# A change to a kernel

A Trainium2 kernel in raw Bass. Each change is traced through the code before it is run; then its result is given, and at the end why.

## The inputs

From the reference program:

~~~python
kernel_name = 'mk_early_fusion_d2_tok_img256_r4_790c99'
~~~

The reference program's inputs, by name, type and shape:

~~~text
x: float32 [64, 64, 64, 4]
txt: float32 [64, 32, 64]
L0_tok_W: float32 [128, 4]
L0_tok_b: float32 [128]
L0_attn_Win: float32 [64, 64]
L0_attn_bin_: float32 [64]
L0_attn_Wout: float32 [64, 64]
L0_attn_bout: float32 [64]
L0_attn_A: float32 [4, 64, 64]
L0_attn_Bm: float32 [4, 64, 64]
L0_attn_Cm: float32 [4, 64, 64]
L0_attn_Dm: float32 [4, 64, 64]
L0_ffn_gate_w: float32 [64, 16]
L0_ffn_gate_b: float32 [16]
L0_ffn_w1: float32 [16, 64, 128]
L0_ffn_b1: float32 [16, 128]
L0_ffn_w2: float32 [16, 128, 64]
L0_ffn_b2: float32 [16, 64]
L0_ffn_gamma: float32 [64]
L0_ffn_beta: float32 [64]
L1_attn_Wq: float32 [64, 512]
L1_attn_bq: float32 [512]
L1_attn_Wk: float32 [64, 512]
L1_attn_bk: float32 [512]
L1_attn_Wv: float32 [64, 512]
L1_attn_bv: float32 [512]
L1_attn_Wu: float32 [512, 64]
L1_attn_bu: float32 [64]
L1_ffn_U_i: float32 [64, 64]
L1_ffn_V_i: float32 [64, 64]
L1_ffn_b_i: float32 [64]
L1_ffn_U_f: float32 [64, 64]
L1_ffn_V_f: float32 [64, 64]
L1_ffn_b_f: float32 [64]
L1_ffn_U_c: float32 [64, 64]
L1_ffn_V_c: float32 [64, 64]
L1_ffn_b_c: float32 [64]
L1_ffn_U_o: float32 [64, 64]
L1_ffn_V_o: float32 [64, 64]
L1_ffn_b_o: float32 [64]
~~~

## The kernel

This version passes the check below. Parts that the changes do not touch are left out, as marked.

~~~python
from contextlib import ExitStack
import concourse.bass as bass
from concourse import mybir
F32 = mybir.dt.float32
F32R = mybir.dt.float32r
BF16 = mybir.dt.bfloat16
ALU = mybir.AluOpType
ACT = mybir.ActivationFunctionType
AX_X = mybir.AxisListType.X
def early_fusion(nc, x, txt, tok_W, tok_b, Win, bin_, Wout, bout, A, Bm, Cm, Dm,
                 gate_w, gate_b, w1, b1, w2, b2, gamma, beta,
                 Wq, bq, Wk, bk, Wv, bv, Wu, bu,
                 U_i, V_i, b_i, U_c, V_c, b_c, U_o, V_o, b_o, out):
    NB, TX, D, NF = x.shape
    TT = txt.shape[1]
    T = TX + TT
# ... lines 17 to 19 left out
    L = A.shape[0]
    HD = tok_W.shape[0]
    E, _, F = w1.shape
# ... lines 23 to 27 left out
    NC = NM // CH
# ... lines 29 to 34 left out
    GA = 16
# ... lines 36 to 38 left out
    with ExitStack() as ctx:
# ... lines 40 to 49 left out
        XC = sb("XC", [128, NM * D])
# ... lines 51 to 55 left out
        ident = sb("ident", [128, 128])
# ... lines 57 to 102 left out
        def S(name):
            if name not in sems:
                sems[name] = sem(name)
            return sems[name]
        PS = ctx.enter_context(nc.psum_tensor("PS", [128, 8, 512], F32))
# ... lines 108 to 120 left out
        Xcen, Xsqr, Xnrm = [t.rearrange("p (m d) -> p m d", d=D) for t in (bdf[0][:, 0:512], bdf[1][:, 0:512], Y1[:, 2560:3072])]
        XFc = XF.rearrange("p (c k a t) -> p c k a t", c=NC, a=2, t=128)
        AO = XD
        XA = BIG[:, 2048:2048 + TOK]
        XAb = XA.rearrange("p (b t) -> p b t", t=T)
# ... lines 126 to 131 left out
        XT = UTf[:, 2048:2560].rearrange("p (n x d) -> p n x d", n=2, x=4)
# ... lines 133 to 142 left out
        Ycen = XC[:, 2048:3072].rearrange("p (r m d) -> p r m d", r=2, d=D)
        Ysqr = Y2[:, 2048:3072].rearrange("p (r m d) -> p r m d", r=2, d=D)
# ... lines 145 to 160 left out
        def ln_dve(dve, p, src, ready, order=range(NC), between=None):
            def front(i, c):
# ... lines 163 to 167 left out
                dve.scalar_tensor_tensor(XC[:, c * 512:c * 512 + 512].rearrange("p (a d) -> p a d", d=D),
                                         st[:, 0, sc].unsqueeze(2).to_broadcast([128, CH, D]), -1.0 / D, src[:, sc, :],
                                         ALU.mult, ALU.add).then_inc(S("ln_c"), 1)
            def back(i, c):
                n = p * NC + i + 1
                sc = slice(c * CH, (c + 1) * CH)
                dve.wait_ge(S("ln_q"), n)
# ... lines 175 to 185 left out
        def ln_act(act, p, order=range(NC), between=None):
            for i, c in enumerate(order):
                act.wait_ge(S("ln_c"), p * NC + i + 1)
                act.activation(Y2[:, c * 512:c * 512 + 512], XC[:, c * 512:c * 512 + 512], ACT.Square).then_inc(S("ln_q"), 1)
# ... lines 190 to 200 left out
        def ln_no(j, r):
            return 2 * NC + 2 * j + r + 1
# ... lines 203 to 219 left out
        def xs_pe(pe, lnp, after):
            for c in range(NC):
# ... lines 222 to 224 left out
                for k in range(4):
                    last = pe.transpose(PS[:, 4 + c % 2, k * 128:k * 128 + 128],
                                        X[:, c * CH + 2 * k:c * CH + 2 * k + 2, :].rearrange("p m d -> p (m d)"), ident[:, :])
# ... lines 228 to 255 left out
        UNITS = []
        for r in range(NR):
            for g in range(NB // GA):
                for v in range(1 << r):
                    n = GA >> r
                    UNITS.append((r, r * (NB // GA) + g, GA * g + n * v, n, RB * (r + 1), v == 0, v == (1 << r) - 1))
        JOBS = [0]
        for un in UNITS:
            JOBS.append(JOBS[-1] + un[3] // 4)
        LAGS = ((1, 2, 2), (2, 3, 4), (2, 3, 4))
# ... lines 266 to 296 stand in the diff
            return g - LS0 if LS0 <= g < LS0 + XS else g - LS1 + XS if g >= LS1 else None
        def units_of(r):
            return [u for u in range(len(UNITS)) if min(UNITS[u][0], 1) == r]
        def begins(g):
            return g == 0 or g - 1 in AT
        def pair_ends(g):
            return g in AT or g == NPR - 1
        def shared(k):
            return 4 * k < XS
        def first_unit(G):
            return [un[1] for un in UNITS].index(G)
        def rows(un):
            return 128 if un[0] < 2 else un[4]
        def scores(un):
            return PS[:, 0:2, 0:un[3] * un[4]].rearrange("p a (b w) -> p a b w", w=un[4])
        def probs(u):
            un = UNITS[u]
            return Pb[u % 3][:, :, 0:un[3] * un[4]].rearrange("p a (b w) -> p a b w", w=un[4])
        def stat_a(u, k):
# ... lines 316 to 321 stand in the diff
            if u == us[0] and UNITS[u][0]:
                return ()
            r, G, v = UNITS[u][0], UNITS[u][1], u - first_unit(UNITS[u][1])
            if G + 1 >= NG or first_unit(G + 1) not in us:
                return ()
            return ((0, 1), (0, 1) if r == 1 and (v == 0) == (UNITS[first_unit(G + 1)][0] == 1) else (), ((), (0,), (1,), ())[v] if r == 2 else ())[r]
        block = ctx.enter_context(nc.Block())
# ... lines 329 to 403 left out
        def _(pool):
            done = {}
            def seq(ins, name):
                done[name] = done.get(name, 0) + 1
# ... lines 408 to 410 left out
            seq(pool.memset(ident[:, :], 0.0), "id0")
            seq(pool.affine_select(out=ident[:, :], in_=ident[:, :], compare_op=ALU.not_equal, fill=1.0,
                               base=0, pattern=[[-1, 128]], channel_multiplier=1), "ident")
# ... lines 414 to 421 left out
            seq(pool.tensor_copy(identb[:, :], ident[:, :]), "identb")
# ... lines 423 to 451 left out
            pool.wait_ge(S("ln_c"), NC)
# ... lines 453 to 458 left out
            pool.wait_ge(S("ln_c"), 2 * NC)
            pool.wait_ge(S("ld_moe"), 16 * 12)
            pool.tensor_tensor(H[:, :, :], H[:, :, :], bet[:, :].unsqueeze(1).to_broadcast([128, NM, D]), ALU.add).then_inc(S("hb"), 1)
            def settle(j, part):
                r = int(part[-1]) if part != "ga" else 0
                no = ln_no(j, r)
                dst = (Ygam, Ynrm)[r]
                if part[0:2] == "sq":
                    pool.wait_ge(S("ln_c"), no)
                    pool.tensor_tensor(Ysqr[:, r, :, :], Ycen[:, r, :, :], Ycen[:, r, :, :], ALU.mult).then_inc(S("ln_q"), 1)
                elif part[0:2] == "pw":
                    pool.wait_ge(S("ln_v"), no)
                    pool.tensor_tensor(st[:, 3, ln_part(r)], st[:, 2, ln_part(r)], mhalf[:, 0:CH], ALU.pow).then_inc(S("ln_r"), 1)
                elif part[0:2] == "mu":
                    pool.wait_ge(S("ln_r"), no)
                    pool.tensor_tensor(dst, Ycen[:, r, :, :], st[:, 3, ln_part(r)].unsqueeze(2).to_broadcast([128, CH, D]),
                                       ALU.mult).then_inc(S("ln_o"), 1)
                else:
                    pool.wait_ge(S("ln_o"), no)
                    pool.tensor_tensor(dst, dst, gam[:, :].unsqueeze(1).to_broadcast([128, CH, D]), ALU.mult).then_inc(S("f_g"), 1)
            def normed(c, part):
                if part == "sq":
                    pool.wait_ge(S("x_c"), c + 1)
                    pool.tensor_tensor(Xsqr, Xcen, Xcen, ALU.mult).then_inc(S("x_q"), 1)
                elif part == "pw":
                    pool.wait_ge(S("x_v"), c + 1)
                    pool.tensor_tensor(st[:, 3, x_part()], st[:, 2, x_part()], mhalf[:, 0:CH], ALU.pow).then_inc(S("x_r"), 1)
                else:
# ... lines 487 to 489 left out
                    pool.tensor_tensor(Xnrm, Xcen, st[:, 3, x_part()].unsqueeze(2).to_broadcast([128, CH, D]), ALU.mult).then_inc(S("x_o"), 1)
# ... lines 491 to 493 left out
                pool.wait_ge(S("m_z"), n - 3)
                pool.tensor_tensor(Rb[:, n % 4, :], XD[:, q * 512:(q + 1) * 512], GB[:, n % NS, :], ALU.mult).then_inc(S("m_xp"), 1)
            def attend(us):
                for u in span_of(us):
                    if u in us:
                        pool.wait_ge(S("a_rv"), u + 1)
                        pool.tensor_tensor(probs(u), probs(u), spread_a(u, 3), ALU.mult).then_inc(S("a_pn"), 1)
# ... lines 501 to 507 stand in the diff
                if begins(g) and g:
                    pool.wait_ge(S("a_z"), JOBS[units_of(AT.index(g - 1))[-1] + 1])
                if g >= POOLX and g < NPR:
                    end = min(a for a in AT[1:] + (NPR - 1,) if a >= g)
                    while ahead <= min(g + 3, end):
                        weigh(ahead)
                        ahead += 1
                for c, part in residual(g, "pw", "mu"):
                    if part == "pw" or c not in (4, 5):
                        normed(c, part)
                for j, part in settling(g, "pw0", "mu0", "ga", "pw1", "mu1"):
                    settle(j, part)
                if g in AT:
                    attend(units_of(AT.index(g)))
        @block.scalar
        def _(act):
# ... lines 524 to 527 left out
            def power(i):
                act.wait_ge(S("p_kry"), i + 1)
                nxt = (Am if i == 0 else (Am2 if i % 2 else Am))
                act.activation(nxt[:, 1, :, :], PS[0:D, 1, 0:L * D].rearrange("p (l m) -> p l m", l=L), ACT.Copy).then_inc(S("p_at"), 1)
# ... lines 532 to 545 left out
            with act.Fori(0, L) as l:
                act.activation(scr[:, :], mhalf[:, 0:1], ACT.Gelu)
                for w in range(NJ + 3):
# ... lines 549 to 552 left out
                    if 0 <= w - 1 < NJ:
# ... lines 554 to 556 left out
                        act.activation(Y2[:, sl], XC[:, sl], ACT.Square).then_inc(S("s_q"), 1)
# ... lines 558 to 599 left out
            def u_out(G, half, b=6):
                act.wait_ge(S("a_u"), 2 * G + half + 1)
                if G >= 2:
                    act.wait_ge(S("a_s"), first_unit(G - 1))
                act.activation(Ub[G % 2][:, :, 2 * half:2 * half + 2, :].rearrange("p b h i -> p h b i"),
                               PS[:, b:b + 2, :].rearrange("p h (b i) -> p h b i", i=RB), ACT.Copy).then_inc(S("u_ev0"), 1)
            def z_out(u, k0):
                r, G, b0, n, w = UNITS[u][0:5]
# ... lines 608 to 614 stand in the diff
                        act.wait_ge(S("a_o"), G - 1)
                    act.activation(Zs[G % 2][:, o + k:o + n:n // 4, :], PS[:, 4, :].rearrange("p (x c) -> p x c", x=4),
                                   ACT.Copy).then_inc(S("z_ev0"), 1)
            def o_out(u):
                R, G, b0 = UNITS[u][0:3]
                b0 = b0 // GA * GA
                act.wait_ge(S("a_o"), G + 1)
                act.activation(AO[:, :].rearrange("p (t b) -> p b t", b=NB)[:, b0:b0 + GA, RB * R:RB * R + RB],
                               PS[:, 6, :].rearrange("p (b i) -> p b i", i=RB), ACT.Identity, bias=bus[:, 0:1]).then_inc(S("o_ev"), 1)
            def p_out(u):
                W = rows(UNITS[u])
                act.wait_ge(S("a_t"), u + 1)
                if u >= 2:
                    act.wait_ge(S("a_z"), JOBS[u - 1])
                act.activation(PT[0:W, u % 2, :, :, :], PS[0:W, 2:4, :].rearrange("p a (x c) -> p a x c", x=4), ACT.Copy).then_inc(S("pt_ev"), 1)
# ... lines 630 to 635 stand in the diff
                        u_out(x + 1, 0)
                    if x - 2 in us:
                        z_out(x - 2, 0)
                    if x and x + 1 in us:
                        u_out(x + 1, 1)
                    if x not in us and x - 1 in us:
                        p_out(x - 1)
                    if x - 2 in us:
                        z_out(x - 2, 2)
                    if x in us:
                        expo(x)
                        if x - 1 in us:
                            p_out(x - 1)
                    if x - 2 in us:
# ... lines 650 to 669 stand in the diff
                    for c, part in in_unit(x - us[0], "c0"):
                        copy_x(c)
# ... lines 672 to 683 stand in the diff
                if shared(k):
                    act.activation(Tb[:, t % 2, :], PS[:, 4 + k % 2, G3 * s:G3 * (s + 1)], ACT.Tanh).then_inc(S("l_t"), 1)
                else:
                    act.activation(Tb[:, t % 2, 0:2 * HN], PS[:, 2 + gate_pair(k), 2 * HN * s:2 * HN * (s + 1)], ACT.Tanh).then_inc(S("l_t"), 1)
                    act.wait_ge(S("l_vo"), t - XS + 1)
                    act.activation(Tb[:, t % 2, 2 * HN:G3], PS[:, 6 + gate_pair(k), HN * s:HN * (s + 1)], ACT.Tanh).then_inc(S("l_to"), 1)
            def tanh_cell(t):
# ... lines 691 to 693 left out
            for g in range(NSLOT):
# ... lines 695 to 697 left out
                early = g < NPR and g % (E // 2) == 2 and g >= E // 2 and (g // (E // 2)) * (E // 2) - 1 not in AT
                if early:
                    product_out(g // (E // 2) - 1)
                n = g - 1 if g - 1 < NPR and not begins(g) else None
# ... lines 702 to 711 left out
                for c, part in residual(g, "c0", "sq"):
                    if part == "c0":
                        copy_x(c)
                    else:
                        squares_x(c)
                for j, part in settling(g, "sq0", "sq1", "t0", "t1"):
                    if part[0] == "t":
                        turned(j, int(part[1]))
                    else:
                        squares(j, int(part[2]))
                for G, half in EARLY.get(g, ()):
                    u_out(G, half, 4)
                if pair_ends(g) and g < NPR:
                    relu(g, 0)
                    if g == AT[0]:
                        u_out(1, 0, 4)
                        u_out(1, 1, 4)
                    product_out(g // (E // 2))
                if g == LS1:
                    o_out(len(UNITS) - 1)
                if g in AT:
                    act.wait_ge(S("gdw"), 16 * NC)
                    (attend0, attend)[AT.index(g)](units_of(AT.index(g)))
        @block.vector
        def _(dve):
            dve.wait_ge(S("ident"), 1)
            for h in range(2):
                dve.tensor_copy(ii[64 * h:64 * h + 64, :], ident[64 * h:64 * h + 64, 64 * h:64 * h + 64]).then_inc(S("ii"), 1)
# ... lines 740 to 743 left out
            def krylov(i):
# ... lines 745 to 748 left out
                if i < nsq:
                    nxt = Am2 if (i + 1) % 2 else Am
                    dve.tensor_copy(nxt[:, 0, :, :], PS[0:D, 2, 0:L * D].rearrange("p (l m) -> p l m", l=L)).then_inc(S("p_am"), 1)
# ... lines 752 to 759 left out
            def ready(c):
                if c in XFOLD:
                    dve.wait_ge(S("tokf"), (NF - 1) * (XFOLD.index(c) + 1))
# ... lines 763 to 767 left out
            pw = PS[:, 3, 0:L * T].rearrange("p (l t) -> p l t", l=L)
            dve.tensor_copy(WB[0:64, :, T // 2:T // 2 + T - 1], pw[0:64, :, 0:T - 1]).then_inc(S("p_wb"), 1)
            dve.tensor_copy(WB[64:128, :, T:T + T // 2 - 1], pw[64:128, :, 0:T // 2 - 1]).then_inc(S("p_wb"), 1)
# ... lines 771 to 887 left out
            def settle(j, k):
                def step(*ks):
                    return k in ks
                if step(0, 1, 2, 3):
                    q, odd = k // 2, k % 2
                    ps = PS[:, 7, :].rearrange("p (m a d) -> p m a d", a=2, d=D)[:, :, odd, :]
                    y = Ysum[:, q * QM:(q + 1) * QM, :]
                    if odd:
                        dve.wait_ge(S("mo_y"), 4 * j + k)
                        dve.tensor_tensor(y, ps, y, ALU.add).then_inc(S("mo_y"), 1)
                    else:
                        dve.wait_ge(S("mo_tp"), 2 * j + q + 1)
                        dve.tensor_tensor(y, ps, X[:, bass.ds(j * CH + q * QM, QM), :], ALU.add).then_inc(S("mo_y"), 1)
                if step(8):
                    dve.wait_ge(S("f_g"), j + 1)
                    h = H[:, bass.ds(j * CH, CH), :]
                    dve.tensor_tensor(h, h, Ygam, ALU.add).then_inc(S("f_h"), 1)
                    dve.wait_ge(S("f_h"), j + 1)
                r = 0 if k < 8 else 1
                src = H[:, bass.ds(j * CH, CH), :] if r else Ysum
                if step(4, 9):
                    if not r:
                        dve.wait_ge(S("mo_y"), 4 * j + 4)
                    dve.tensor_reduce(st[:, 0, ln_part(r)], src, AX_X, ALU.add).then_inc(S("ln_s"), 1)
                if step(5, 10):
                    dve.wait_ge(S("ln_s"), ln_no(j, r))
                    dve.scalar_tensor_tensor(Ycen[:, r, :, :], st[:, 0, ln_part(r)].unsqueeze(2).to_broadcast([128, CH, D]), -1.0 / D,
                                             src, ALU.mult, ALU.add).then_inc(S("ln_c"), 1)
                if step(6, 11):
                    dve.wait_ge(S("ln_q"), ln_no(j, r))
                    dve.tensor_reduce(st[:, 2, ln_part(r)], Ysqr[:, r, :, :], AX_X, ALU.add).then_inc(S("ln_v0"), 1)
                if step(7, 12):
                    dve.wait_ge(S("ln_v0"), ln_no(j, r))
                    dve.tensor_scalar(st[:, 2, ln_part(r)], st[:, 2, ln_part(r)], 1.0 / D, EPS, ALU.mult, ALU.add).then_inc(S("ln_v"), 1)
                if step(13, 14):
                    a = k - 13
                    r = slice(64 * a, 64 * a + 64)
                    dve.wait_ge(S("xs_h"), 2 * (NC + j) + a + 1)
                    dve.tensor_scalar(XAc[64:128, j, :, a, :, :], PS[r, 7, :].rearrange("p (k s b) -> p k s b", k=4, s=2),
                                      1.0, None, ALU.add).then_inc(S("xs_l"), 1)
# ... lines 928 to 932 left out
                dve.tensor_tensor(Rb[:, n % 4, :], XD[:, q * 512:(q + 1) * 512], GB[:, n % NS, :], ALU.mult).then_inc(S("m_x"), 1)
            def bias_in(c):
                dve.wait_ge(S("b2x"), c + 1)
                xc = X[:, c * CH:(c + 1) * CH, :]
                dve.tensor_tensor(xc, PS[:, gate_bank(c), :].rearrange("p (m d) -> p m d", d=D), xc, ALU.add).then_inc(S("b2a"), 1)
            def z_out(u, k0):
                r, G, b0, n, w = UNITS[u][0:5]
# ... lines 940 to 946 stand in the diff
                        dve.wait_ge(S("a_o"), G - 1)
                    dve.tensor_copy(Zs[G % 2][:, o + k:o + n:n // 4, :], PS[:, 5, :].rearrange("p (x c) -> p x c", x=4)).then_inc(S("z_ev1"), 1)
            def total(u):
                dve.wait_ge(S("a_e"), u + 1)
                dve.tensor_reduce(stat_a(u, 1), probs(u), AX_X, ALU.add).then_inc(S("a_sm"), 1)
                dve.wait_ge(S("a_sm"), u + 1)
                if UNITS[u][0] == 0:
# ... lines 954 to 964 left out
            def less_max(u):
                dve.wait_ge(S("a_s"), u + 1)
                dve.tensor_reduce(stat_a(u, 0), scores(UNITS[u]), AX_X, ALU.max).then_inc(S("a_mx"), 1)
                dve.wait_ge(S("a_mx"), u + 1)
                if u >= 3:
                    dve.wait_ge(S("a_t"), u - 2)
                dve.tensor_tensor(probs(u), scores(UNITS[u]), spread_a(u, 0), ALU.subtract).then_inc(S("a_sub"), 1)
            def keys_out(u):
                W = rows(UNITS[u])
# ... lines 974 to 980 stand in the diff
                        masked(x)
                    if x == 1:
                        total(0)
                    if x == us[-1] + 2:
                        dve.wait_ge(S("a_z"), JOBS[us[-1]])
                        weigh(AT[0] + 1)
                        weigh(AT[0] + 2)
# ... lines 988 to 991 left out
                    if x - 2 in us:
                        z_out(x - 2, 2)
                    if x - 1 in us:
                        keys_out(x - 1)
                    if x in us and x:
                        total(x)
            def attend(us):
# ... lines 999 to 1014 stand in the diff
                hc = H[:, q * QM:(q + 1) * QM, :]
                if a == 0:
                    dve.wait_ge(S("ao_tp"), q + 1)
                else:
                    dve.wait_ge(S("a_h"), 2 * q + 1)
                dve.tensor_tensor(hc, ps[:, :, a, :], hc, ALU.add).then_inc(S("a_h"), 1)
            def norm(c, k):
# ... lines 1022 to 1025 left out
                if k == 1:
# ... lines 1027 to 1029 left out
                    dve.scalar_tensor_tensor(Xcen, st[:, 0, x_part()].unsqueeze(2).to_broadcast([128, CH, D]), -1.0 / D, h,
                                             ALU.mult, ALU.add).then_inc(S("x_c"), 1)
                if k == 2:
                    dve.wait_ge(S("x_q"), c + 1)
                    dve.tensor_reduce(st[:, 2, x_part()], Xsqr, AX_X, ALU.add).then_inc(S("x_v0"), 1)
                if k == 4:
                    dve.wait_ge(S("x_r"), c + 1)
                    dve.wait_ge(S("x_tp"), c)
                    dve.tensor_tensor(Xnrm, Xcen, st[:, 3, x_part()].unsqueeze(2).to_broadcast([128, CH, D]), ALU.mult).then_inc(S("x_o"), 1)
# ... lines 1039 to 1067 left out
            def residual_part(c, part):
                if part[0] in "rq":
                    att_residual(c, int(part[1]), "rq".index(part[0]))
                elif part == "ones":
                    dve.wait_ge(S("ao_tp"), 2 * c + 2)
                    dve.memset(XF[D:D + 1, c * CW:(c + 1) * CW], 1.0).then_inc(S("ones"), 1)
                elif part[0] == "n":
                    norm(c, int(part[1]))
                else:
                    copy_x(c)
# ... lines 1078 to 1080 left out
            for g in range(NSLOT):
                t = step_at(g)
                if begins(g) and g:
                    dve.wait_ge(S("a_z"), JOBS[units_of(AT.index(g - 1))[-1] + 1])
                if begins(g) and g < NPR:
# ... lines 1086 to 1094 left out
                if ahead <= g + 2 < NPR and not (g in AT or g + 1 in AT):
# ... lines 1096 to 1107 left out
                for c, part in residual(g, "r0", "q0", "r1", "q1", "n0", "n1", "ones", "n2", "n3", "mu", "c1"):
                    if part == "mu":
# ... lines 1110 to 1112 left out
                    residual_part(c, part)
                for j, part in settling(g, *["k%d" % k for k in range(15)]):
                    settle(j, int(part[1:]))
                if g in AT:
# ... lines 1117 to 1119 left out
                    (attend0, attend)[AT.index(g)](units_of(AT.index(g)))
            output(T // 4 - 1)
        @block.tensor
        def _(pe):
# ... lines 1124 to 1126 left out
            pe.wait_ge(S("ident"), 1)
            pe.wait_ge(S("ld_a"), 64)
            for l in range(L):
                last = pe.transpose(PS[0:D, 1, l * D:l * D + D], Am[:, 0, l, :], ident[0:D, 0:D])
# ... lines 1131 to 1156 left out
            for h in range(2):
                for a in range(3):
                    last = pe.transpose(PS[:, 6 + h, a * 128:a * 128 + 128], bds[:, 3 * h + a, :], ident[:, :])
                last.then_inc(S("p_bd"), 1)
            xk = halves(X)
            def normalised(j):
# ... lines 1163 to 1165 left out
                for k in range(KC):
                    mm = pe.transpose(PS[:, 4 + j % 2, k * 128:k * 128 + 128], xk[:, j * KC + k, :, :].rearrange("p h d -> p (h d)"), ident[:, :])
# ... lines 1168 to 1197 left out
            def feature_major(j):
                for k in range(KC):
                    mm = pe.transpose(PS[:, 4 + j % 2, k * 128:k * 128 + 128], UT[:, j * KC + k, :, :].rearrange("p h d -> p (h d)"), ident[:, :])
# ... lines 1201 to 1259 left out
            for k in range(3):
                for c in range(NP):
                    last = pe.transpose(PS[:, 6 + k // 2, (k % 2 * NP + c) * D:(k % 2 * NP + c + 1) * D],
                                        W3s[:, k, c * 128:(c + 1) * 128], ident[0:D, 0:D])
# ... lines 1264 to 1288 left out
            def gates_turn(c):
                if c >= 2:
                    pe.wait_ge(S("b2a"), c - 1)
                pe.transpose(PS[:, gate_bank(c), 0:128], G2[:, c, :, :].rearrange("p e m -> p (e m)"), ident[:, :]).then_inc(S("g_tp"), 1)
# ... lines 1293 to 1306 left out
            def borrow(*until):
                for name, n in lent[0]:
                    pe.wait_ge(S(name), n)
                lent[0] = until
            def sums_out(j, q):
                pe.wait_ge(S("m_mo"), 2 * j + q + 1)
                borrow(("mo_y", 4 * j + 2 * q + 2))
                for k in range(QM):
                    last = pe.transpose(PS[:, 7, k * 128:(k + 1) * 128], MO[:, q * 512 + k * 128:q * 512 + (k + 1) * 128], ident[:, :])
                last.then_inc(S("mo_tp"), 1)
            def norm_out(j):
                pe.wait_ge(S("ln_o"), ln_no(j, 1))
                borrow(("xs_h", 2 * (NC + j) + 2), ("xs_l", 2 * (NC + j) + 2))
                for k in range(4):
                    last = pe.transpose(PS[:, 7, k * 128:k * 128 + 128], Ynrm[:, 2 * k:2 * k + 2, :].rearrange("p m d -> p (m d)"), ident[:, :])
                last.then_inc(S("xs_tp"), 1)
            def att_out(c, h):
                q = 2 * c + h
                pe.wait_ge(S("o_ev"), 4 * (c // 2) + 4)
                borrow(("a_h", 2 * q + 2))
                for k in range(QM):
                    m = q * QM + k
                    mm = pe.transpose(PS[:, x_bank(c), k * 128:(k + 1) * 128], AO[:, m * 128:(m + 1) * 128], ident[:, :])
                mm.then_inc(S("ao_tp"), 1)
            def turn_x(c):
                pe.wait_ge(S("x_o"), c + 1)
                borrow(("x_f", c + 1), ("x_g", c + 1))
                for k in range(4):
                    mm = pe.transpose(PS[:, x_bank(c), k * 128:(k + 1) * 128],
                                      Xnrm[:, 2 * k:2 * k + 2, :].rearrange("p m d -> p (m d)"), ident[:, :])
                mm.then_inc(S("x_tp"), 1)
            def gates_x(k, gs):
                if 0 in gs:
                    pe.wait_ge(S("x_f"), k // 4 + 1)
                    pe.wait_ge(S("x_g"), k // 4 + 1)
                    pe.wait_ge(S("ones"), k // 4 + 1)
# ... lines 1343 to 1377 left out
            def out_tp(k):
# ... lines 1379 to 1381 left out
                for m in range(2):
                    for a in range(2):
                        for h in range(2):
                            r = slice(64 * h, 64 * h + 64)
                            o = slice(64 * a + HN * h, 64 * a + HN * h + HN)
                            mm = pe.matmul(PS[o, 4 + k % 2, m * D:(m + 1) * D], HB[r, 2 * m + a, :], ident[r, r], start=True, stop=True)
# ... lines 1388 to 1408 left out
            def queries(G, half, nU, nO, nX, b=6):
                r, b0 = G // (NB // GA), G % (NB // GA) * GA
                pe.wait_ge(S("u_ev0"), nU)
                if b == 6:
                    pe.wait_ge(S("o_ev"), nO)
                    pe.wait_ge(S("xt_ev"), nX)
                    borrow()
                pe.wait_ge(S("xs_h"), 2 * NC + 4 * r + 4)
                pe.wait_ge(S("xs_l"), 2 * NC + 4 * r + 4)
                for h in range(2):
                    p = slice(64 * h, 64 * h + 64)
                    mm = pe.matmul(PS[:, b + h, :], MMs[p, half, :, :].rearrange("p a d -> p (a d)"), XAb[p, b0:b0 + GA, RB * r:RB * r + RB],
                                   start=True, stop=True)
                mm.then_inc(S("a_u"), 1)
            def score(u):
                r, G, b0, n, w = UNITS[u][0:5]
                pe.wait_ge(S("u_ev0"), 2 * G + 2)
                if u:
                    pe.wait_ge(S("a_sub"), u)
                if r == 0:
                    for x in range(4):
                        for k in range(4):
                            for a in range(2):
                                p = slice(64 * a, 64 * a + 64)
                                mm = pe.matmul(PS[RB * k:RB * k + RB, a, x * 128:(x + 1) * 128], XAb[p, b0 + 4 * x + k, 0:RB],
# ... lines 1434 to 1436 left out
                for b in range(n):
                    for a in range(2):
                        p = slice(64 * a, 64 * a + 64)
                        pe.matmul(PS[:, a, b * w:(b + 1) * w], Ub[G % 2][p, b0 % GA + b, :, :].rearrange("p h i -> p (h i)"),
                                  XAb[p, b0 + b, 0:w], start=(b == 0), stop=False)
                for a in range(2):
                    mm = pe.matmul(scores(UNITS[u])[:, a, :, RB * r:RB * r + RB], identb[:, :],
                                   mask[:, :].unsqueeze(1).to_broadcast([128, n, RB]), start=False, stop=True)
                mm.then_inc(S("a_s"), 1)
            def turn_s(u):
                pe.wait_ge(S("st_ev"), u + 1)
                for a in range(2):
                    for x in range(4):
                        mm = pe.transpose(PS[:, a, x * 128:(x + 1) * 128], Pb[u % 3][:, a, x * 128:(x + 1) * 128], ident[:, :])
                mm.then_inc(S("a_s"), 1)
            def turn_p(u):
                W = rows(UNITS[u])
                pe.wait_ge(S("a_pn"), u + 1)
                if u:
                    pe.wait_ge(S("pt_ev"), u)
                for a in range(2):
                    for x in range(4):
                        mm = pe.transpose(PS[0:W, 2 + a, x * 128:(x + 1) * 128], Pb[u % 3][:, a, x * W:(x + 1) * W], ident[:, :])
# ... lines 1460 to 1472 stand in the diff
                r, _, b0, n, w = UNITS[u][0:5]
                pe.wait_ge(S("pt_ev"), u + 1)
# ... lines 1475 to 1494 stand in the diff
                                   start=(c < 2), stop=(c >= 2))
                mm.then_inc(S("a_o"), 1)
            def attend0(us):
                nU, nO, nX = 4, 0, 0
                for x in span_of(us):
                    if x == 0:
                        continue
# ... lines 1502 to 1505 left out
                    if x + 1 in us:
                        queries(x + 1, 0, nU, nO, nX)
                        nU += 1
# ... lines 1509 to 1517 left out
                    if x + 1 in us:
                        queries(x + 1, 1, nU, nO, nX)
                        nU += 1
                    if x not in us and x - 1 in us:
                        turn_p(x - 1)
                    if x - 2 in us:
                        gather(x - 2, 2)
                    if x - 1 in us:
                        if x in us:
                            turn_p(x - 1)
                        turn_keys(x - 1, nU)
                        nX += 1
                    if x - 2 in us:
                        project(x - 2, x - 2, nU)
                        nO += 1
# ... lines 1533 to 1557 stand in the diff
                        if x == us[0]:
                            sums_out(NC - 1, 1)
                        else:
                            norm_out(NC - 1)
                    for c, part in in_unit(x - us[0], "ao0", "ao1", "turn"):
                        pe.wait_ge(S("u_ev0"), nU)
                        pe.wait_ge(S("xt_ev"), nX)
                        if part == "turn":
# ... lines 1566 to 1568 left out
                borrow()
# ... lines 1570 to 1572 left out
            for g in range(NSLOT):
                t = step_at(g)
                if begins(g) and g:
                    U = units_of(AT.index(g - 1))[-1] + 1
                    G = UNITS[U - 1][1] + 1
                    pe.wait_ge(S("a_sub"), U)
                    pe.wait_ge(S("pt_ev"), U)
                    pe.wait_ge(S("xt_ev"), U)
                    pe.wait_ge(S("u_ev0"), 2 * G)
                if g == AT[0] + 3:
                    pe.wait_ge(S("z_ev0"), (JOBS[units_of(0)[-1] + 1] + 1) // 2)
                    pe.wait_ge(S("z_ev1"), JOBS[units_of(0)[-1] + 1] // 2)
                    pe.wait_ge(S("o_ev"), NB // GA)
# ... lines 1586 to 1593 stand in the diff
                        project(NG - 1, len(UNITS) - 1, 2 * NG)
                if g < NPR and g not in (AT[0] + 1, AT[0] + 2):
                    up(g)
                if 2 <= g < NPR and not begins(g) and not begins(g - 1):
                    down(g - 2)
                if t is not None and t % 4 >= 2 and 4 * (t // 4 + 1) < T and step_at(g + 4 - t % 4) is not None:
                    gates_x(t // 4 + 1, (0, 1) if t % 4 == 2 else (2,))
# ... lines 1601 to 1609 left out
                for c, part in residual(g, "ao0", "ao1", "turn"):
                    if part == "turn":
# ... lines 1612 to 1614 left out
                for j, part in settling(g, "s0", "s1", "out"):
# ... lines 1616 to 1619 left out
                for G, half in EARLY.get(g, ()):
                    if G == 4 and half == 0:
                        pe.wait_ge(S("l_t"), XS)
                        pe.wait_ge(S("l_out"), XS // 4 - 1)
                    queries(G, half, 2 * G + half, 0, 0, b=4)
                if g == AT[0]:
                    pe.wait_ge(S("m_h"), g)
                    score(0)
                    queries(1, 0, 2, 0, 0, b=4)
                    down(g - 1)
                    turn_s(0)
                    queries(1, 1, 3, 0, 0, b=4)
# ... lines 1632 to 1637 left out
                if g in AT:
# ... lines 1639 to 1641 left out
                    borrow()
                    (attend0, attend)[AT.index(g)](units_of(AT.index(g)))
# ... lines 1644 to 1668 left out
~~~

## The check

Each version is built for the chip and then run in the instruction-level simulator with its race detector on. The run must end, and the outputs must be finite and agree with the reference within bounds. A version can fail by a data race, a semaphore race, a deadlock, NaN or inf, wrong values, a read of memory that it has not written, or a refusal by the build. The simulator fills memory that was never written with NaN and refuses most reads of bytes that still belong to an earlier tile.

## Change 1, to the kernel above

~~~diff
--- before.py
+++ after.py
@@ -266,31 +266,36 @@
         def due(x, us, k):
             return [u for u in us if u + LAGS[UNITS[u][0]][k] == x and (k < 2 or UNITS[u][6])]
         TAIL_DVE = {0: (2, 3, 4, 5), 1: (6, 7), 2: (8, 9), 3: (10,), 4: (11, 12), 6: (13, 14)}
-        TAIL_POOL = {0: ("sq0",), 1: ("pw0", "mu0", "ga"), 2: ("sq1",), 4: ("pw1", "mu1")}
+        TAIL_POOL = {1: ("pw0", "mu0", "ga"), 4: ("pw1", "mu1")}
+        TAIL_ACT = {1: 0, 4: 1}
         EARLY = {46: ((0, 0),), 47: ((0, 1),), 91: ((4, 0),), 92: ((4, 1),), 93: ((5, 0),), 94: ((5, 1),)}
         NPR = NQ * E // 2
         AT = (3 * E - 1, NPR - 1)
-        LS0 = 3 * E + 11
+        LS0 = 3 * E + 10
         XS = T // 3
         LS1 = NPR + 1
         NSLOT = LS1 + T - XS
         POOLX = NPR
         SB = [E * (j + 1) for j in range(NC)]
         LATER = dict(s0=-5, k0=-4, k1=-4, s1=2, k2=3, k3=3, k4=4, k5=4, sq0=4, k6=5, k7=5, pw0=5, mu0=6, ga=6, k8=8, k9=8, k10=9,
-                     sq1=9, k11=10, k12=10, pw1=10, mu1=11, out=12, t0=13, t1=13, k13=13, k14=13)
-        XB = (3 * E + 4, 3 * E + 15, None, None, NPR + 12, NPR + 28)
+                     sq1=9, k11=10, k12=10, pw1=10, mu1=11, out=13, t0=14, t1=14, k13=14, k14=14)
+        def settle_slot(j, p):
+            if j == 1 and p in ("out", "t0", "t1", "k13", "k14"):
+                return SB[j] + LATER[p] - 1
+            return SB[j] + LATER[p] + (7 if j == 2 and p not in ("s0", "k0", "k1") else 0)
+        XB = (3 * E + 2, 3 * E + 13, None, None, NPR + 12, NPR + 28)
         XALONE = dict(ao0=0, r0=0, q0=1, ao1=2, r1=2, q1=3, n0=4, n1=5, sq=6, n2=7, n3=7, pw=7, ones=8, mu=9, turn=10, c0=10, c1=11)
         XLATER = dict(ao0=0, ao1=1, r0=0, q0=0, r1=1, q1=1, n0=1, n1=1, ones=2, sq=2, n2=3, n3=3, pw=3, mu=4, turn=5, c0=5, c1=5)
-        XU = {2: 12, 3: 18}
-        ULATER = dict(ao0=0, r0=0, q0=0, ao1=1, r1=1, q1=1, n0=1, n1=1, ones=2, sq=1, n2=2, n3=2, pw=2, mu=3, turn=4, c0=4, c1=4)
+        XU = {2: dict(ao0=11, r0=11, q0=11, ao1=12, r1=12, q1=12, n0=13, n1=14, sq=14, n2=15, n3=15, pw=15, mu=15, ones=17, turn=19, c0=19, c1=19),
+              3: dict(ao0=16, r0=16, q0=16, ao1=20, r1=20, q1=20, n0=21, n1=22, sq=22, n2=23, n3=23, pw=23, mu=23, ones=24, turn=26, c0=26, c1=26)}
         def x_bank(c):
             return 0 if XB[c] is not None and XB[c] >= NPR else 7
         def gate_pair(k):
             return (k + 1) % 2
         def in_unit(i, *parts):
-            return [(c, p) for c in XU for p in parts if XU[c] + ULATER[p] == i]
+            return [(c, p) for c in XU for p in parts if XU[c][p] == i]
         def settling(g, *parts):
-            return [(j, p) for j in range(NC) for p in parts if SB[j] + LATER[p] == g and (j < NC - 1 or p in ("s0", "k0", "k1"))]
+            return [(j, p) for j in range(NC) for p in parts if settle_slot(j, p) == g and (j < NC - 1 or p in ("s0", "k0", "k1"))]
         def residual(g, *parts):
             return [(c, p) for c in range(NC) for p in parts if XB[c] is not None and XB[c] + (XALONE if XB[c] >= NPR else XLATER)[p] == g]
         def step_at(g):
@@ -316,6 +321,13 @@
             return am[:, u % 3, k, 0:2 * UNITS[u][3]].rearrange("p (a b) -> p a b", a=2)
         def spread_a(u, k):
             return stat_a(u, k).unsqueeze(3).to_broadcast([128, 2, UNITS[u][3], UNITS[u][4]])
+        JR2 = JOBS[[un[0] for un in UNITS].index(2)]
+        def z_bank(q):
+            return 4 if q >= JR2 else 4 + q % 2
+        def z_done(n):
+            return (min(n, JR2) + 1) // 2 + max(0, n - JR2), min(n, JR2) // 2
+        def key_bank(u):
+            return 5 if UNITS[u][0] == 2 else 7
         def span_of(us):
             return range(us[0], us[-1] + LAGS[UNITS[us[-1]][0]][2] + 1)
         def next_u(u, us):
@@ -501,7 +513,7 @@
                     if UNITS[us[0]][0]:
                         for part in TAIL_POOL.get(u - us[0], ()):
                             settle(NC - 1, part)
-                        for c, part in in_unit(u - us[0], "sq", "pw", "mu"):
+                        for c, part in in_unit(u - us[0], "pw", "mu"):
                             normed(c, part)
             ahead = POOLX
             for g in range(NSLOT):
@@ -608,7 +620,7 @@
                 o = b0 % GA
                 for k in range(k0, min(k0 + 2, n // 4)):
                     q = JOBS[u] + k
-                    if q % 2:
+                    if q % 2 and q < JR2:
                         continue
                     act.wait_ge(S("a_z"), q + 1)
                     if G >= 2:
@@ -630,6 +642,12 @@
             def expo(u):
                 act.wait_ge(S("a_sub"), u + 1)
                 act.activation(probs(u), probs(u), ACT.Exp).then_inc(S("a_e"), 1)
+            def squares(j, r):
+                act.wait_ge(S("ln_c"), ln_no(j, r))
+                act.activation(Ysqr[:, r, :, :], Ycen[:, r, :, :], ACT.Square).then_inc(S("ln_q"), 1)
+            def squares_x(c):
+                act.wait_ge(S("x_c"), c + 1)
+                act.activation(Xsqr, Xcen, ACT.Square).then_inc(S("x_q"), 1)
             def attend0(us):
                 for x in span_of(us):
                     if x and x + 1 in us:
@@ -650,20 +668,25 @@
                         o_out(x - 2)
             def attend(us):
                 for x in span_of(us):
-                    nxt = next_u(x, us) if x in us else ()
+                    r, nxt = (UNITS[x][0], next_u(x, us)) if x in us else (None, ())
+                    if r == 1 and 0 in nxt:
+                        u_out(UNITS[x][1] + 1, 0)
+                    for u in due(x, us, 0):
+                        p_out(u)
                     for u in due(x, us, 2):
                         if u != us[-1]:
                             o_out(u)
-                    if 0 in nxt:
-                        u_out(UNITS[x][1] + 1, 0)
-                    for u in due(x, us, 0):
-                        p_out(u)
                     if x in us:
                         expo(x)
                     for u in due(x, us, 1):
                         z_out(u, 0)
-                    if 1 in nxt:
-                        u_out(UNITS[x][1] + 1, 1)
+                    for half in nxt:
+                        if r == 2 or half == 1:
+                            u_out(UNITS[x][1] + 1, half)
+                    if x - us[0] in TAIL_ACT:
+                        squares(NC - 1, TAIL_ACT[x - us[0]])
+                    for c, part in in_unit(x - 1 - us[0], "sq"):
+                        squares_x(c)
                     if x == us[0] + 6:
                         turned(NC - 1, 0)
                         turned(NC - 1, 1)
@@ -672,12 +695,6 @@
             def copy_x(c):
                 act.wait_ge(S("x_tp"), c + 1)
                 act.activation(XFc[0:D, c, :, 0, :], PS[0:D, x_bank(c), :].rearrange("p (k t) -> p k t", k=4), ACT.Copy).then_inc(S("x_f"), 1)
-            def squares(j, r):
-                act.wait_ge(S("ln_c"), ln_no(j, r))
-                act.activation(Ysqr[:, r, :, :], Ycen[:, r, :, :], ACT.Square).then_inc(S("ln_q"), 1)
-            def squares_x(c):
-                act.wait_ge(S("x_c"), c + 1)
-                act.activation(Xsqr, Xcen, ACT.Square).then_inc(S("x_q"), 1)
             def tanh_gates(t):
                 s, k = t % 4, t // 4
                 act.wait_ge(S("l_vg"), t + 1)
@@ -940,7 +957,7 @@
                 o = b0 % GA
                 for k in range(k0, min(k0 + 2, n // 4)):
                     q = JOBS[u] + k
-                    if q % 2 == 0:
+                    if q % 2 == 0 or q >= JR2:
                         continue
                     dve.wait_ge(S("a_z"), q + 1)
                     if G >= 2:
@@ -974,7 +991,7 @@
                 dve.wait_ge(S("a_xt"), u + 1)
                 if u >= 2:
                     dve.wait_ge(S("a_z"), JOBS[u - 1])
-                dve.tensor_copy(XT[0:W, u % 2, :, :], PS[0:W, 7, 0:4 * D].rearrange("p (x d) -> p x d", d=D)).then_inc(S("xt_ev"), 1)
+                dve.tensor_copy(XT[0:W, u % 2, :, :], PS[0:W, key_bank(u), 0:4 * D].rearrange("p (x d) -> p x d", d=D)).then_inc(S("xt_ev"), 1)
             def attend0(us):
                 for x in span_of(us):
                     if x in us:
@@ -999,16 +1016,16 @@
                 for x in span_of(us):
                     if x - 1 in us:
                         total(x - 1)
-                    for k in TAIL_DVE.get(x - 1 - us[0], ()):
-                        settle(NC - 1, k)
-                    for c, part in in_unit(x - 1 - us[0], "r0", "q0", "r1", "q1", "n0", "n1", "ones", "n2", "n3", "c1"):
-                        residual_part(c, part)
                     if x in us:
                         less_max(x)
                     for u in due(x, us, 0):
                         keys_out(u)
                     for u in due(x, us, 1):
                         z_out(u, 0)
+                    for k in TAIL_DVE.get(x - 1 - us[0], ()):
+                        settle(NC - 1, k)
+                    for c, part in in_unit(x - 1 - us[0], "r0", "q0", "r1", "q1", "n0", "n1", "ones", "n2", "n3", "c1"):
+                        residual_part(c, part)
             def att_residual(c, h, a):
                 q = 2 * c + h
                 ps = PS[:, x_bank(c), :].rearrange("p (m a d) -> p m a d", a=2, d=D)
@@ -1460,13 +1477,16 @@
                 mm.then_inc(S("a_t"), 1)
             def turn_keys(u, nU):
                 r, _, b0, n, w = UNITS[u][0:5]
-                pe.wait_ge(S("u_ev0"), nU)
                 pe.wait_ge(S("xt_ev"), u)
-                borrow()
+                if r < 2:
+                    pe.wait_ge(S("u_ev0"), nU)
+                    borrow()
+                else:
+                    pe.wait_ge(S("z_ev1"), z_done(JR2)[1])
                 m = n // 4
                 for x in range(4):
                     for k in range(m):
-                        mm = pe.matmul(PS[w * k:w * k + w, 7, x * D:(x + 1) * D], XAb[0:64, b0 + m * x + k, 0:w], ident[0:64, 0:64],
+                        mm = pe.matmul(PS[w * k:w * k + w, key_bank(u), x * D:(x + 1) * D], XAb[0:64, b0 + m * x + k, 0:w], ident[0:64, 0:64],
                                        start=True, stop=True)
                 mm.then_inc(S("a_xt"), 1)
             def gather(u, k0):
@@ -1475,20 +1495,24 @@
                 pe.wait_ge(S("xt_ev"), u + 1)
                 ks = range(k0, min(k0 + 2, n // 4))
                 for k in ks:
-                    if JOBS[u] + k >= 2:
-                        pe.wait_ge(S("z_ev%d" % ((JOBS[u] + k) % 2)), (JOBS[u] + k) // 2)
+                    q = JOBS[u] + k
+                    n0, n1 = z_done(q if q >= JR2 else max(0, q - 1))
+                    if q >= JR2 or q % 2 == 0:
+                        pe.wait_ge(S("z_ev0"), n0)
+                    if q == JR2 or q < JR2 and q % 2:
+                        pe.wait_ge(S("z_ev1"), n1)
                 for x in range(4):
                     for k in ks:
                         p = slice(w * k, w * k + w)
                         for a in range(2):
-                            mm = pe.matmul(PS[64 * a:64 * a + 64, 4 + (JOBS[u] + k) % 2, x * 128:(x + 1) * 128], XT[p, u % 2, x, :],
+                            mm = pe.matmul(PS[64 * a:64 * a + 64, z_bank(JOBS[u] + k), x * 128:(x + 1) * 128], XT[p, u % 2, x, :],
                                            PT[p, u % 2, a, x, :], start=True, stop=True)
                         if x == 3:
                             mm.then_inc(S("a_z"), 1)
             def project(G, u, nU):
                 pe.wait_ge(S("u_ev0"), nU)
-                pe.wait_ge(S("z_ev0"), (JOBS[u + 1] + 1) // 2)
-                pe.wait_ge(S("z_ev1"), JOBS[u + 1] // 2)
+                pe.wait_ge(S("z_ev0"), z_done(JOBS[u + 1])[0])
+                pe.wait_ge(S("z_ev1"), z_done(JOBS[u + 1])[1])
                 pe.wait_ge(S("o_ev"), G)
                 for c in range(NP):
                     mm = pe.matmul(PS[64 * (c % 2):64 * (c % 2) + 64, 6, :], NPt[:, c, :], Zs[G % 2][:, :, RB * c:RB * c + RB],
@@ -1533,25 +1557,27 @@
             def attend(us):
                 nU, nO, nX = 2 * UNITS[us[0]][1] + 4, UNITS[us[0]][1], us[0]
                 for x in span_of(us):
-                    nxt = next_u(x, us) if x in us else ()
+                    r, nxt = (UNITS[x][0], next_u(x, us)) if x in us else (None, ())
                     if x in us and x != us[0]:
                         score(x)
+                    if r == 1 and 0 in nxt:
+                        queries(UNITS[x][1] + 1, 0, nU, nO, nX)
+                        nU += 1
+                    for u in due(x, us, 0):
+                        turn_p(u)
                     for u in due(x, us, 2):
                         if u != us[-1]:
                             project(UNITS[u][1], u, nU)
                             nO += 1
-                    if 0 in nxt:
-                        queries(UNITS[x][1] + 1, 0, nU, nO, nX)
-                        nU += 1
                     for u in due(x, us, 0):
-                        turn_p(u)
                         turn_keys(u, nU)
-                        nX += 1
+                        nX = u + 1 if UNITS[u][0] < 2 else nX
                     for u in due(x, us, 1):
                         gather(u, 0)
-                    if 1 in nxt:
-                        queries(UNITS[x][1] + 1, 1, nU, nO, nX)
-                        nU += 1
+                    for half in nxt:
+                        if r == 2 or half == 1:
+                            queries(UNITS[x][1] + 1, half, nU, nO, nX)
+                            nU += 1
                     if x - us[0] in (0, 6):
                         pe.wait_ge(S("u_ev0"), nU)
                         pe.wait_ge(S("xt_ev"), nX)
@@ -1586,8 +1612,8 @@
                 if t:
                     gates_h(t)
                     if t == XS:
-                        pe.wait_ge(S("z_ev0"), (JOBS[-1] + 1) // 2)
-                        pe.wait_ge(S("z_ev1"), JOBS[-1] // 2)
+                        pe.wait_ge(S("z_ev0"), z_done(JOBS[-1])[0])
+                        pe.wait_ge(S("z_ev1"), z_done(JOBS[-1])[1])
                     if t % 4 == 0 and not begins(g):
                         out_tp(t // 4 - 1)
                     if t == XS:
~~~

### Trace

1. Hunks in order.
- H1, schedule constants: `sq0`, `sq1` leave `TAIL_POOL` for `TAIL_ACT`; `LS0` goes from 3E+11 to 3E+10; `out..k14` move one slot later; `settle_slot` delays most parts of j=2 by 7; `XB[0:2]` move 2 earlier; `XU` gets new slots per part.
- H2: `JR2`, `z_bank`, `z_done`, `key_bank` (bank 5 for r=2).
- H3: Pool drops the in-unit `sq`.
- H4, H8: r=2 z jobs all go to ACT (bank 4, `z_ev0`), none to DVE.
- H5, H7: `squares`, `squares_x` are defined earlier.
- H6: ACT `attend` is reordered and gains the squares (`ln_q`, `x_q`).
- H9: `keys_out` reads `key_bank(u)`.
- H10: DVE tail work moves to the end of each trip.
- H11: `turn_keys` for r=2 drops the `u_ev0` wait and `borrow()`, waits on `z_ev1`.
- H12: `gather`, `project` waits use `z_done`.
- H13: PE `attend` is reordered; `nX` counts r<2 only.
- H14: waits at `t == XS` use `z_done`.

2. Sizes. `EARLY` at 46, 47 beside `AT[0] = 3E-1` fits E=16, AT[0]=47. `o_ev >= 4*(c//2)+4` gives NB//GA=4. With three `LAGS` rows, NR=3: units 0-3 (r=0, n=16), 4-11 (r=1, n=8), 12-27 (r=2, n=4). JOBS[4]=16, JOBS[12]=32=JR2, JOBS[28]=48. In the second `attend`, us[0]=4. These values are inferred; NPR is not printed.

3. z counts. ACT evacuates even q<32 (16 jobs) and q=32..47 (16 more); DVE evacuates odd q<32 (16). `z_done(48)` = (32,16), `z_done(32)` = (16,16). In `gather`: q=0 waits 0; q=2 uses `z_done(1)`=(1,0), `z_ev0>=1`; q=3 uses `z_done(2)`, `z_ev1>=1`; q=32 waits `z_ev0>=16`, which includes q=30; q=33 waits 17, the evacuation of q=32; q=47 waits 31. Each write of bank 4 follows its last reader. The unchanged wait at `AT[0]+3` uses 16 jobs, (8,8), the same as `z_done(16)`.

4. Bank 5 for keys. `turn_keys(12)` runs at x=14, since the lag is 2, and waits `z_ev1>=16`. Job 31 belongs to unit 11, gathered at x=13 on PE and evacuated by DVE in its trip 13. Does that evacuation need anything later on PE? It needs `a_z>=32` and `a_o>=G-1`=6, both earlier. Successive key writes are guarded by `xt_ev>=u`. `keys_out(u)` waits `a_xt>=u+1` and `a_z>=JOBS[u-1]`; for u=14 that is gather(12) at x=15, while keys_out(14) is at x=16. Afterwards `out_tp` writes bank 4+k%2 once PE has waited `xt_ev>=U` at `begins(g)`. Bank 5 has an ordered owner at each use.

5. `nX` for bank 7. Keys 4..11 use bank 7. `turn_keys(11)` at x=12 sets nX=12, and it stays 12, which is exactly the last `xt_ev` that reads bank 7.

6. Who writes bank 7 in the r=2 part of `attend`? `att_out` and `turn_x` use `x_bank(c)`=7 for c=2,3 (`XB[c]` is None). `queries` with b=6 writes `PS[:, b + h]`, banks 6 and 7. Its guards are `u_ev0>=nU`, `o_ev`, `xt_ev`, `borrow()`, `xs_h`, `xs_l`. `att_out` and `turn_x` are preceded by `u_ev0>=nU`. `borrow()` waits for what is lent and then empties the list. Removing it from r=2 `turn_keys` leaves the loan standing until the next `queries`, `att_out` or `turn_x`, or the closing `borrow()`, which still waits.

7. Query slots for r=2: `((), (0,), (1,), ())[v]`. G=8: x=13, 14; G=9: x=17, 18; G=10: x=21, 22; G=11: none. PE in-unit slots, x=i+4: c=2 ao0 15, ao1 16, turn 23; c=3 ao0 20, ao1 24, turn 30. The span ends at 27+4=31.
- x=15: `att_out(2,0)` waits `o_ev>=8`. project(G=7) is at x=11+2=13, so it is available. DVE r0, q0 run at the end of trip 16 and raise `a_h` to 10; `att_out(2,1)` at the end of PE trip 16 waits for that. DVE trip 16 needs score(16), keys(14) and no later PE work, so no cycle forms.
- x=17: `queries` borrows `a_h>=12`, from the end of DVE trip 17, which needs score(17) and `a_xt>=16` from `turn_keys(15)`. In the new order `turn_keys` precedes `queries`, which closes it.
- x=20: `att_out(3,0)` lends `a_h>=14`; DVE serves it at the end of trip 21 and `queries` at x=21 waits. The `a_h` order is 9..12, then 13, 14, then 15, 16 in trip 25.
- x=23: `turn_x(2)` waits `x_o>=3`, Pool `mu` at u=19. ACT `copy_x` at x=23, DVE c1 in trip 24; `att_out(3,1)` at x=24 borrows both. DVE trip 24 needs score(24) and keys(22), issued before.
- x=30: `turn_x(3)`, c1 in DVE trip 31, inside the span; the closing `borrow()` is met.

8. Project against query at bank 6. For r=1, PE now issues queries half 0 (nU+1), then `project` waiting `u_ev0>=nU`. ACT issues `u_out(.,0)` first, then `p_out`, `o_out`, matching. `u_out` waits `a_s>=first_unit(G-1)`, met earlier. The later half waits `o_ev>=nO`, and `o_out` comes before on ACT. For r=2, project at x=19, 23, 27 and queries at 21, 22 wait nO; ACT's `o_out` precedes `u_out`. The orders agree on both engines.

9. Norm chain c=2. DVE n0 trip 18, n1 trip 19, ACT `squares_x` trip 19 end, DVE n2, n3 trip 20 end, Pool `pw` and `mu` at end of u=19. Is there a cycle? Pool u=19 first needs `a_rv>=20`, from total(19) at the start of DVE trip 20. DVE trip 20 needs keys(18): PE x=20 does `turn_p(18)`, needing `a_pn>=19`, Pool u=18. Satisfied. Pool u=20 follows; `turn_p(20)` is at x=22. c=3 n1 (trip 27) overwrites `Xcen` long after `mu` of c=2; that order runs through `x_o`, `x_tp`, then `ao_tp` waited by DVE in trip 25. `ones` for c=2 is in trip 22; its target XF and its remaining guards are in lines left out.

10. Tail settle. DVE k2..5 at the end of trip 5 (offset 1); ACT squares offset 1 waits `ln_c`; DVE k6, k7 trip 6; Pool pw0 at u=5 needs `ln_v`. DVE trip 6 needs `keys_out(5)`, hence `turn_p(5)` and `a_pn>=6`, raised by Pool at u=5 before pw0. No cycle. k10 in trip 8, ACT offset 4 is x=8, k11 in trip 9, Pool pw1 at u=8 after its multiply: the same pattern. ACT trip 5 needs nothing DVE issues after its trip 5 tail. `ln_q` increments now all come from ACT in order.

11. Slot schedule. j=2, SB=48: s0 43, s1 57, k2/k3 58, out 68, t 69. Bank 7 loans: c=0 ao 50, 51, turn 55 (c1 55); s1 57; j=3 (if NC>4) s0 59, k0/k1 60; c=1 ao 61, 62, turn 66; j=3 s1 66; out 68. Each reader's slot is no later than that of the next borrower, whose `borrow()` waits for it. `mo_y` order: j=2 k3 at 58 precedes j=3 k0 at 60. k0 of j=3 writes `Ysum` q=0 at 60, after k5 of j=2 at 59 reads it; DVE k6 at 60 is issued later than k0 only if j order says so, and j=2 comes first, so k6 waits `ln_q`, which follows k5's `ln_c`. That closes the overwrite. The MO buffer held until s1 at 57 is rewritten by `product_out`, whose guards are left out, as are those of `gates_x` against `LS0`=58; `gates_x(0)` needs `x_f>=1`, from slot 55, and k=4 needs c=1 at slot 66, before step 14 at slot 72.

12. Weighing. No printed count disagrees and no cycle appears. The riskiest new access is `turn_keys` writing bank 5, closed by `pe.wait_ge(S("z_ev1"), z_done(JR2)[1])` and `xt_ev>=u`. The remaining risk lies in the shifted slots of step 11, with guards left out; a race or deadlock there is possible but not shown. The forecast is a pass.

Verdict before the run: it passes the check (chance of passing: 66 in 100).

### Result

The version deadlocked.

~~~text
DeadlockException: Deadlock detected!
simulate(): machine quiescent with 15 timeline(s) still parked — deadlock:
  Core 0: DVE waits for PE, PE waits for DVE.
  The program has branches, so an instruction said to be still to come may never run.
  Core 0: DVE is stuck at I-3649 (EventSemaphore, just before kernel.py:994): a_xt (Sem233) is 9 and must be >= 10. PE I-7706 (Matmult, kernel.py:1489) would add 1, but comes 26 instructio
~~~

## Trying a fix

The message, cut before PE's blocking wait, stops DVE in `keys_out(9)`, trip 11: it needs `turn_keys(9)`. At PE x=11 `queries(8, 0)` comes first and needs `xs_l` from k13, k14 of the last chunk, both directly and by the `norm_out` loan. The change moved DVE's tail, offset 6, behind `keys_out(9)`: a cycle. Offset 5 puts them at the end of trip 10, after `keys_out(8)`, with `norm_out` and `turned` at x=10 independent of later DVE work.

The same order fails at x=14: `turn_keys(12)` waits `z_ev1>=16`, but job 31 belongs to `gather(11)`, later on PE (lag 3). Trace step 4 put it at 13. Unit 12 must keep bank 7, its `borrow()` and its `nX` count; bank 5 serves from unit 13.

~~~diff
--- before.py
+++ after.py
@@ -266,5 +266,5 @@
         def due(x, us, k):
             return [u for u in us if u + LAGS[UNITS[u][0]][k] == x and (k < 2 or UNITS[u][6])]
-        TAIL_DVE = {0: (2, 3, 4, 5), 1: (6, 7), 2: (8, 9), 3: (10,), 4: (11, 12), 6: (13, 14)}
+        TAIL_DVE = {0: (2, 3, 4, 5), 1: (6, 7), 2: (8, 9), 3: (10,), 4: (11, 12), 5: (13, 14)}
         TAIL_POOL = {1: ("pw0", "mu0", "ga"), 4: ("pw1", "mu1")}
         TAIL_ACT = {1: 0, 4: 1}
@@ -328,5 +328,5 @@
             return (min(n, JR2) + 1) // 2 + max(0, n - JR2), min(n, JR2) // 2
         def key_bank(u):
-            return 5 if UNITS[u][0] == 2 else 7
+            return 5 if JOBS[u] > JR2 else 7
         def span_of(us):
             return range(us[0], us[-1] + LAGS[UNITS[us[-1]][0]][2] + 1)
@@ -1479,5 +1479,5 @@
                 r, _, b0, n, w = UNITS[u][0:5]
                 pe.wait_ge(S("xt_ev"), u)
-                if r < 2:
+                if key_bank(u) == 7:
                     pe.wait_ge(S("u_ev0"), nU)
                     borrow()
@@ -1572,5 +1572,5 @@
                     for u in due(x, us, 0):
                         turn_keys(u, nU)
-                        nX = u + 1 if UNITS[u][0] < 2 else nX
+                        nX = u + 1 if key_bank(u) == 7 else nX
                     for u in due(x, us, 1):
                         gather(u, 0)
~~~

`xs_l` now rises in trip 10, before PE's `queries(8, 0)` needs it. `turn_keys(12)` waits only for `u_ev0>=19` and earlier keys; `queries(9, 1)` then waits `xt_ev>=13`. `turn_keys(13)` at x=15 finds job 31 evacuated in DVE trip 14. The later loans of bank 7, recounted through x=31, close without a cycle. What remains is a race or a cycle in the later, partly left-out lines that the early stop hid. Chance of passing: 77 in 100.

The patched version passed the check.

The patched version was not run on a chip. The pass confirms that the four hunks together leave no deadlock or race that the check finds; neither the hunk `5: (13, 14)` nor the three `key_bank` hunks ran alone, so the cycle at x=14 rests on counting. The first cycle is cured by order: DVE now waits for `turned` before `total(10)`. The second comes not from the moved tail but from the `z_ev1` wait that the change added; unit 12's keys give up bank 5 and with it that wait. Running the tail settle before `keys_out` again would also break the first cycle, but that was not run.

## Why change 1 failed

The deciding rule comes from the code: engines issue in program order, so no wait may depend on an increment issued behind it through a cycle of engines. Before the change, the tail settle stood ahead of `keys_out` in each DVE trip, and `turn_keys` had no wait on `z_ev1`. A chip would hang too: the Trainium skill, "Debugging Trainium Hangs", names unsatisfiable semaphore waits as a cause.

The trace in hindsight. Step 10 followed the tail only to k11 and never visited `6: (13, 14)`. Step 6 looks only at the r=2 part, and no step asks who pays the loan made by `norm_out`, which falls due at x=11. Setting PE's `queries(UNITS[x][1] + 1, 0, nU, nO, nX)`, which at x=11 waits for that loan ahead of `turn_keys(9)`, beside DVE's `TAIL_DVE.get(x - 1 - us[0], ())`, now below `keys_out`, shows the first cycle.

The trace also gave r=1 units the r=0 lags in several places, though `LAGS[1]` is (2, 3, 4). In step 4 that put job 31 at x=13 instead of 14, so that `a_z>=32` seemed to come before `turn_keys(12)`, and it hid the second cycle. Step 5's `turn_keys(11)` is at x=13, not 12. Step 7's project(G=7) is at x=15, not 13. In step 10, DVE trip 6 needs `keys_out(4)`, not `keys_out(5)`. Step 12's "no cycle appears" is false, and the `z_ev1` wait that it names as closing bank 5 belongs to the second cycle.

To carry over. When a block moves from the start to the end of an engine's loop trip, list every semaphore it increments and check, for every entry of its schedule table, whether another engine waits on that count (deferred `borrow()` waits included) before producing what the trip now waits for first. For an added wait, check that nothing its count needs is issued behind the wait itself. Read each unit's lag from its own row.
